# A change to a kernel

A Trainium2 kernel in raw Bass. Each change is traced through the code before it is run; then its result is given, and at the end why.

## The inputs

From the reference program:

~~~python
kernel_name = 'mk_adj_resnorm_d1_adj_r2_04494c'
_drawn_inputs = setup_inputs
def setup_inputs(seed: int=0):
    np.random.seed(seed)
    _w = jnp.asarray
    def _rec_inputs():
        import jax
        import jax.numpy as jnp
        _gk = jax.random.key(seed)
        x = -0.001003 + 1 * jax.random.normal(jax.random.fold_in(_gk, 1), (4096, 128), jnp.float32)
        _a = jax.random.bernoulli(jax.random.fold_in(_gk, 2), 0.00390625, (4096, 4096))
        adj = _a.astype(jnp.int32)
        return (x, adj)
    x, adj = _rec_inputs()
    def _L0_gnn_setup():
        import jax, jax.numpy as jnp
        import numpy as np
        IN_FEATURES = 128
        OUT_FEATURES = 128
        N_HEADS = 4
        N_HIDDEN = OUT_FEATURES // N_HEADS
        N_NODES = 3072
        SLOPE = 0.01
        MASK_VAL = -9000000000000000.0
        key = jax.random.key(seed)
        k1, k2, k3, k4 = jax.random.split(key, 4)
        h = jax.random.normal(k1, (N_NODES, IN_FEATURES), dtype=jnp.float32)
        adj_mat = jax.random.randint(k2, (N_NODES, N_NODES), 0, 2, dtype=jnp.int32)
        W = jax.random.normal(k3, (IN_FEATURES, N_HIDDEN * N_HEADS), dtype=jnp.float32) * (1.414 * np.sqrt(2.0 / (IN_FEATURES + N_HIDDEN * N_HEADS)))
        a = jax.random.normal(k4, (N_HEADS, 2 * N_HIDDEN, 1), dtype=jnp.float32) * (1.414 * np.sqrt(2.0 / (2 * N_HIDDEN + 1)))
        return {'h': h, 'adj_mat': adj_mat, 'W': W, 'a': a}
    _L0_gnn_all = _L0_gnn_setup()
    _L0_gnn_in = {k: v for k, v in _L0_gnn_all.items() if k in ('W', 'a')}
    del _L0_gnn_all
    return {'x': x, 'adj': adj, 'L0_gnn_W': _L0_gnn_in['W'], 'L0_gnn_a': _L0_gnn_in['a']}
def setup_inputs(seed=0):
    import zlib
    import numpy as np
    out = dict(_drawn_inputs(seed))
    spreads = {}
    factors = {}
    for name, (base, spread) in spreads.items():
        noise = np.random.default_rng([zlib.crc32(name.encode()), seed]).standard_normal(out[name].shape)
        drawn = base * np.exp(spread * noise) if base else spread * noise
        out[name] = jnp.asarray(drawn.astype(out[name].dtype))
    for name, factor in factors.items():
        out[name] = (out[name] * factor).astype(out[name].dtype)
    return out
~~~

## The kernel

This version passes the check below. Lines that stand in the diff are not repeated here, as marked.

~~~python
import concourse.bass as bass
from concourse import mybir
from contextlib import ExitStack
def graph_attention_residual_norm(
    nc: bass.Bass,
    x: bass.AP,
    adj: bass.AP,
    W: bass.AP,
    a: bass.AP,
    score_rows: bass.AP,
    out: bass.AP,
):
    fp32 = mybir.dt.float32
    bf16 = mybir.dt.bfloat16
    fp8 = mybir.dt.float8e4
    i32 = mybir.dt.int32
    u32 = mybir.dt.uint32
    u8 = mybir.dt.uint8
    ALU = mybir.AluOpType
    ACT = mybir.ActivationFunctionType
    AX = mybir.AxisListType
    N, F = x.shape
    H = a.shape[0]
    D = F // H
    K = D + 1
# ... lines 26 to 41 stand in the diff
    BANK = 512
    NB_ACC = NT // PER
    READS = NB_ACC // 2
    DVE_TILES = (1,)
    BY_MATMUL = (0, 1)
    ACT_STORES = tuple(range(0, STEPS, 2))
    CONVERT_SPAN = GROUPS - 8
    DVE_STORE_LAG, ACT_STORE_LAG = 4, 6
    JOIN_AT = 2
    FINISH_AT = (4, 6)
    X_AT = 10
    S4_AFTER = 8
    CONVERT_FIRST = 5
    BIG = float(2 ** 60)
    TINY = float(2.0 ** -100)
# ... lines 57 to 63 stand in the diff
    LATE_STORES = {0: (12, 13), 1: (14,), 2: (15,)}
    def dve_tiles(g):
        return DVE_TILES[g % len(DVE_TILES)]
    def j_by_matmul(g):
        return bool(BY_MATMUL[g % len(BY_MATMUL)])
    def act_stores(k):
        return k < STEPS or k % STEPS in ACT_STORES
    def stores_before(k, by_act):
        return sum(act_stores(i) == by_act for i in range(k))
    act_before = [0]
    dve_before = [0]
# ... lines 75 to 81 stand in the diff
        return ((s % H) * NB_ACC + j) % ACC
    def reads_before(s, j):
        had = [(s0, j0) for s0 in range(s) for j0 in range(NB_ACC) if bank_of(s0, j0) == bank_of(s, j)]
        return had[-1][0] * READS + had[-1][1] // 2 + 1 if had else None
    ctx = ExitStack()
    with ctx:
        def sb(name, shape, dt):
            return ctx.enter_context(nc.sbuf_tensor(name, shape, dt))
        def pb(name, shape, dt):
            return ctx.enter_context(nc.psum_tensor(name, shape, dt))
        def sem(name):
# ... lines 93 to 101 stand in the diff
        heads = sb("heads", [P, NT, H, K], fp32)
        joined = sb("joined", [P, NT, 2, K], fp32)
        y = sb("y", [P, NT, F], fp32)
        rden = sb("rden", [P, NT, H], fp32)
        stats = sb("stats", [P, NT, 6], fp32)
        moments = sb("moments", [P, NT, 2], fp32)
# ... lines 108 to 113 stand in the diff
        avec = sb("avec", [P, H, 2, D], fp32)
        wprod = sb("wprod", [P, H, 2, D], fp32)
        wa = sb("wa", [P, 2, H], fp32)
        wx = sb("wx", [P, H, K], fp32)
        xsum = sb("xsum", [P, XSUMS], fp32)
        sT = sb("sT", [P, N // P, H], fp32)
        t = sb("t", [P, T, H], fp32)
        tneg = sb("tneg", [P, T, H], fp32)
        tbig = sb("tbig", [P, T, H], fp32)
        eA = sb("eA", [P, T, H], fp32)
        eB = sb("eB", [P, T, H], fp32)
        ab = sb("ab", [P, N // P, H, 2], fp32)
        tmax = sb("tmax", [P, H], fp32)
        tcol = sb("tcol", [H, 1], fp32)
# ... lines 128 to 154 stand in the diff
        srow_in = [sem(f"srow_in{i}") for i in range(2)]
        s4_out, y_out = sem("s4_out"), sem("y_out")
        ident_ready, consts_ready = sem("ident_ready"), sem("consts_ready")
        pool_chain = sem("pool_chain")
        dve_chain = sem("dve_chain")
        wx_ready = sem("wx_ready")
        start_filled = sem("start_filled")
        start_read_act = sem("start_read_act")
        start_read_dve = sem("start_read_dve")
# ... lines 164 to 171 stand in the diff
        act_above, dve_above = sem("act_above"), sem("dve_above")
        i_ready, j_ready = sem("i_ready"), sem("j_ready")
        group_summed = sem("group_summed")
# ... lines 175 to 180 stand in the diff
            else:
                eng.wait_ge(start_read_act, u + 1 - sum(v < u for v in VECTOR_READS))
        def was_stored(eng, k):
            eng.wait_ge(stored_act if act_stores(k) else stored_dve, stores_before(k + 1, act_stores(k)))
        block = ctx.enter_context(nc.Block())
        x_tiles = x.rearrange("(b q r) f -> q b (r f)", q=P, r=R)
        x_rows = x.rearrange("(c j p) f -> c p j f", p=P, j=NT)
        out_rows = out.rearrange("(c j p) f -> c p j f", p=P, j=NT)
        @block.sync
        def _(sp):
            sp.dma_start(xq.rearrange("p b r f -> p b (r f)"), x_tiles).then_inc(x_in, 16)
            sp.dma_start(wraw[:, :], W).then_inc(w_in, 16)
            sp.dma_start(avec[:, :, :, :].rearrange("p h k d -> p (h k d)"),
                         a.rearrange("h e o -> (h e o)").partition_broadcast(P)).then_inc(a_in, 16)
            def load_adj(k):
                if k >= 2:
                    sp.wait_ge(rows_converted, k - 1)
                n, half = k // 2, k % 2
                sp.dma_start(adj_rows[:, k % 2, :],
                             adj[n * P:(n + 1) * P, half * HALF:(half + 1) * HALF]).then_inc(adj_in[k % 2], 16)
# ... lines 201 to 208 stand in the diff
                load_adj(k)
            start_was_read(sp, U_ST - 1)
            sp.dma_start(score_rows, s4).then_inc(s4_out, 16)
            load_adj(S4_AFTER)
            sp.wait_ge(s4_out, 16)
            load_srow(0)
            load_srow(1)
            sp.dma_start(y[:, :, :], x_rows[0]).then_inc(y_in, 16)
# ... lines 217 to 224 stand in the diff
                    if CONVERT_AT[i] == gc and k < NCH * STEPS:
                        load_adj(k)
                if gc == X_AT and c:
                    sp.wait_ge(y_normed, c)
                    sp.dma_start(out_rows[c - 1], y[:, :, :]).then_inc(y_out, 16)
                    sp.wait_ge(y_out, 16 * c)
                    sp.dma_start(y[:, :, :], x_rows[c]).then_inc(y_in, 16)
            sp.wait_ge(y_normed, NCH)
            sp.dma_start(out_rows[NCH - 1], y[:, :, :]).then_inc(y_out, 16)
            sp.wait_ge(y_out, 16 * NCH)
        @block.gpsimd
        def _(pool):
            made = [0]
            def link(ins):
                made[0] += 1
                ins.then_inc(pool_chain, 1)
                pool.wait_ge(pool_chain, made[0])
# ... lines 242 to 267 stand in the diff
                pool.tensor_tensor(rstd[:, :], rstd[:, :], power[:, :], ALU.pow).then_inc(rstd_ready, 1)
        @block.scalar
# ... lines 270 to 287 stand in the diff
                    store_edges(p // 4)
                    store_edges(p // 4 + 1)
# ... lines 290 to 318 stand in the diff
                    if STORE_AT[i] == gc and act_stores(STEPS + i):
                        store_edges((c + 1) * STEPS + i)
        @block.vector
        def _(dve):
            made = [0]
            def link(ins):
                made[0] += 1
                ins.then_inc(dve_chain, 1)
                dve.wait_ge(dve_chain, made[0])
            def convert(k):
                dve.wait_ge(adj_in[k % 2], 16 * (k // 2 + 1))
                if k >= 2:
                    dve.wait_ge(words_turned, k - 1)
                nc.vector.tensor_scalar(edge_rows[:, k % 2, :], adj_rows[:, k % 2, :], 0.0, EDGE,
# ... lines 333 to 346 stand in the diff
            w3 = wraw[:, :].rearrange("p (h d) -> p h d", h=H)
            link(nc.vector.tensor_tensor(wprod[:, :, :, :], w3.unsqueeze(2).broadcast_to([P, H, 2, D]),
                                         avec[:, :, :, :], ALU.mult))
            link(nc.vector.tensor_reduce(wa[:, :, :].rearrange("p k h -> p h k"), wprod[:, :, :, :], AX.X, ALU.add))
            nc.vector.tensor_copy(wx[:, :, 0:D], w3)
            nc.vector.tensor_copy(wx[:, :, D:K], wa[:, 1, :].unsqueeze(2)).then_inc(wx_ready, 1)
            for k in range(CONVERT_FIRST):
                convert(k)
            start_was_read(dve, U_MEAN - 1)
            link(nc.vector.tensor_copy(t[:, :, :], h1[:, :, :, D]))
            nc.vector.tensor_reduce(tmax[:, :], t[:, :, :].rearrange("p t h -> p h t"), AX.X,
                                    ALU.max).then_inc(tmax_ready, 1)
            nc.vector.memset(h1[:, :, :, D], 1.0)
            dve.wait_ge(consts_ready, 1)
            dve.wait_ge(start_filled, U_MEAN + 1)
# ... lines 362 to 369 stand in the diff
                                    ALU.mult).then_inc(tdiag_ready, 1)
# ... lines 371 to 376 stand in the diff
            dve.wait_ge(start_read_dve, len(VECTOR_READS))
            for to in (eA, eB):
                last = nc.vector.tensor_tensor(to[:, :, :], t[:, :, :],
                                               tall[:, :].unsqueeze(1).broadcast_to([P, T, H]), ALU.subtract)
            last.then_inc(exp_in, 1)
            start_was_read(dve, U_ST)
            link(nc.vector.tensor_tensor(sT[:, :, :], sT[:, :, :],
                                         tall[:, :].unsqueeze(1).broadcast_to([P, N // P, H]), ALU.add))
            nc.vector.tensor_scalar(ab[:, :, :, 0], sT[:, :, :], 0.99, 0.0, ALU.mult, ALU.min)
# ... lines 386 to 418 stand in the diff
                    dve.wait_ge(stored_act, stores_before(STEPS * (c + 1), True))
                    if c and stores_before(STEPS * (c + 1), False):
                        dve.wait_ge(stored_dve, stores_before(STEPS * (c + 1), False))
                if g == 0:
                    dve.wait_ge(a_split, H)
                    dve.wait_ge(b_split, H)
                if g >= ISLOTS:
                    dve.wait_ge(group_summed, g - ISLOTS + 1)
                nc.vector.scalar_tensor_tensor(imat[:, g % ISLOTS, :].bitcast(u32),
                                               above[:, g % CSLOTS, :].bitcast(u32), I_SHIFT,
# ... lines 429 to 435 stand in the diff
                    dve.wait_ge(group_summed, j_groups[n - JSLOTS] + 1)
                nc.vector.tensor_tensor(jmat[:, n % JSLOTS, :].bitcast(u32), imat[:, g % ISLOTS, :].bitcast(u32),
# ... lines 438 to 444 stand in the diff
                    nc.vector.tensor_reduce(joined[:, i * NT // READS:(i + 1) * NT // READS, :, :], view, AX.X,
                                            ALU.add).then_inc(sums_read, 1)
                dve.wait_ge(sums_read, (s + 1) * READS)
                if s == 0:
                    dve.wait_ge(exp_done, 3)
                rows = ab[:, c * NT:(c + 1) * NT, h, :]
                link(nc.vector.tensor_tensor(joined[:, :, :, :], joined[:, :, :, :],
                                             rows.unsqueeze(3).broadcast_to([P, NT, 2, K]), ALU.mult))
                link(nc.vector.tensor_tensor(heads[:, :, h, :], joined[:, :, 0, :], joined[:, :, 1, :], ALU.add))
            def finish(c, part):
                if part == 0:
                    link(nc.vector.reciprocal(rden[:, :, :], heads[:, :, :, D]))
                    link(nc.vector.tensor_tensor(heads[:, :, :, 0:D], heads[:, :, :, 0:D],
                                                 rden[:, :, :].unsqueeze(3).broadcast_to([P, NT, H, D]), ALU.mult))
                    dve.wait_ge(y_in, 16 * (c + 1))
                    y4 = y[:, :, :].rearrange("p j (h d) -> p j h d", h=H)
                    link(nc.vector.tensor_tensor(y4, y4, heads[:, :, :, 0:D], ALU.add))
                    for j in range(NT):
                        last = nc.vector.bn_stats(stats[:, j, :], y[:, j, :])
                    link(last)
                    for j in range(NT):
                        last = nc.vector.bn_aggr(moments[:, j, :], stats[:, j, :])
                    last.then_inc(moments_ready, 1)
                else:
                    dve.wait_ge(rstd_ready, c + 1)
                    for j in range(NT):
                        last = nc.vector.tensor_scalar(y[:, j, :], y[:, j, :], moments[:, j, 0:1], rstd[:, j:j + 1],
                                                       ALU.subtract, ALU.mult)
# ... lines 473 to 479 stand in the diff
                for i in range(STEPS if c + 1 < NCH else 0):
                    if STORE_AT[i] == gc and not act_stores(STEPS + i):
                        store_edges((c + 1) * STEPS + i)
                    if CONVERT_AT[i] == gc:
                        convert((c + 1) * STEPS + i)
                if b == JOIN_AT and s:
                    join(s - 1)
                if not j_by_matmul(g):
                    make_j(g)
                if c and gc in FINISH_AT:
                    finish(c - 1, FINISH_AT.index(gc))
            join(NCH * H - 1)
            finish(NCH - 1, 0)
            finish(NCH - 1, 1)
        @block.tensor
        def _(pe):
            def turn_words(k):
                pe.wait_ge(rows_converted, k + 1)
                if k >= 2:
# ... lines 499 to 506 stand in the diff
                    start_was_read(pe, u - ACC)
# ... lines 508 to 517 stand in the diff
                if p % 8 == 0:
# ... lines 519 to 528 stand in the diff
            nc.tensor.matmul(free_bank(U_MEAN)[0:XSUMS, 0:H * K], xsum[:, :],
                             wx[:, :, :].rearrange("p h k -> p (h k)"), start=True, stop=True).then_inc(start_filled, 1)
# ... lines 531 to 558 stand in the diff
                if not j_by_matmul(g):
                    pe.wait_ge(j_ready, j_before[g + 1])
                for j in range(NT):
                    bank = bank_of(s, j // PER)
                    if b == 0 and j % PER == 0:
                        had = reads_before(s, j // PER)
                        if had:
                            pe.wait_ge(sums_read, had)
                        nc.tensor.matmul(acc[:, bank, :, :], ones[:, :],
# ... lines 568 to 576 stand in the diff
                                             skip_group_check=True)
                            j_m = edges[:, c % 2, b, cols].bitcast(fp8)
                        else:
                            nc.tensor.matmul(to[:, 0:KP], i_m, weights[:, k, h, 0:KP], start=False, stop=False,
# ... lines 581 to 587 stand in the diff
    import concourse.bacc as bacc
    from concourse.bass_utils import run_bass_kernel_spmd
    nc = bacc.Bacc("TRN2", target_bir_lowering=False, num_devices=1)
    arrays = {"x": x, "adj": adj, "W": L0_gnn_W, "a": L0_gnn_a}
    arrays = {name: np.ascontiguousarray(value) for name, value in arrays.items()}
    args = [nc.dram_tensor(name, v.shape, mybir.dt.from_np(v.dtype), kind="ExternalInput").ap()
            for name, v in arrays.items()]
    heads = arrays["a"].shape[0]
    rows, features = arrays["x"].shape
    score_rows = nc.dram_tensor("score_rows", (heads, rows), mybir.dt.float32, kind="Internal").ap()
    out = nc.dram_tensor("out", (rows, features), mybir.dt.float32, kind="ExternalOutput").ap()
    graph_attention_residual_norm(nc, *args, score_rows, out)
    r = run_bass_kernel_spmd(nc, [arrays], core_ids=[0])
    return r.results[0]["out"]
~~~

## The check

Each version is built for the chip and then run in the instruction-level simulator with its race detector on. The run must end, and the outputs must be finite and agree with the reference within bounds. A version can fail by a data race, a semaphore race, a deadlock, NaN or inf, wrong values, a read of memory that it has not written, or a refusal by the build. The simulator fills memory that was never written with NaN and refuses most reads of bytes that still belong to an earlier tile.

## Change 1, to the kernel above

~~~diff
--- before.py
+++ after.py
@@ -26,16 +26,19 @@
     PARTS = 3
     KP = PARTS * K
     P = 128
-    R = 4
+    R = 2
     B = N // (P * R)
     T = B * R
+    GT = 4
+    GB = GT // R
+    G = T // GT
     CH = 1024
     NCH = N // CH
     NT = CH // P
     HB = B // 2
     HALF = N // 2
     STEPS = 2 * NT
-    GROUPS = H * B
+    GROUPS = H * G
     ALLG = NCH * GROUPS
     ACC = 6
     PER = 2
@@ -57,7 +60,7 @@
     EPS = 1e-5
     CSLOTS, ISLOTS, JSLOTS = 4, 3, 3
     EDGE, I_SHIFT = -0.125, 5
-    XSUMS = B
+    XSUMS = N // BANK
     CONVERT_AT = [i * CONVERT_SPAN // (STEPS - 1) for i in range(STEPS)]
     TURN_AT = [at + 1 for at in CONVERT_AT]
     STORE_AT = [at + (ACT_STORE_LAG if i in ACT_STORES else DVE_STORE_LAG) for i, at in enumerate(CONVERT_AT)]
@@ -75,7 +78,7 @@
     j_groups = [g for g in range(ALLG) if not j_by_matmul(g)]
     j_before = [0]
     for g in range(ALLG):
-        act_before.append(act_before[-1] + R - dve_tiles(g))
+        act_before.append(act_before[-1] + GT - dve_tiles(g))
         dve_before.append(dve_before[-1] + dve_tiles(g))
         j_before.append(j_before[-1] + (not j_by_matmul(g)))
     def bank_of(s, j):
@@ -93,9 +96,9 @@
             return ctx.enter_context(nc.semaphore(name))
         adj_rows = sb("adj_rows", [P, 2, HALF], i32)
         edge_rows = sb("edge_rows", [P, 2, HALF], fp8)
-        edges = sb("edges", [P, 2, B, CH * R], u8)
-        above = sb("above", [P, CSLOTS, CH * R], u8)
-        ij = sb("ij", [P, ISLOTS + JSLOTS, CH * R], u8)
+        edges = sb("edges", [P, 2, G, GB * CH * R], u8)
+        above = sb("above", [P, CSLOTS, GB * CH * R], u8)
+        ij = sb("ij", [P, ISLOTS + JSLOTS, GB * CH * R], u8)
         imat, jmat = ij[:, 0:ISLOTS, :], ij[:, ISLOTS:, :]
         weights = sb("weights", [P, T + 1, H, 2 * KP], bf16)
         srow = sb("srow", [P, 2, CH], fp32)
@@ -108,6 +111,7 @@
         rstd = sb("rstd", [P, NT], fp32)
         power = sb("power", [P, NT], fp32)
         ident = sb("ident", [P, P], fp32)
+        ident16 = sb("ident16", [P, P], bf16)
         ones = sb("ones", [P, P], bf16)
         onesf = sb("onesf", [H, P], fp32)
         wraw = sb("wraw", [P, F], fp32)
@@ -128,27 +132,40 @@
         tdiag = sb("tdiag", [H, H], fp32)
         tall = sb("tall", [P, H], fp32)
         meanw = sb("meanw", [P, H, K], fp32)
-        split_a = sb("split_a", [P, T + 1, K], fp32)
+        split = sb("split", [P, T * K], fp32)
         ij32 = ij[:, :, :].rearrange("p s c -> p (s c)").bitcast(fp32)
         h1 = ij32[:, 0:T * H * K].rearrange("p (t h k) -> p t h k", t=T, h=H)
-        split_b = ij32[:, T * H * K:T * H * K + (T + 1) * K].rearrange("p (t k) -> p t k", k=K)
-        early = edges[:, 1, :, :].rearrange("p b c -> p (b c)").bitcast(fp32)
+        late_above = above[:, CSLOTS - 3:, :].rearrange("p s c -> p (s c)").bitcast(fp32)[:, 0:2 * T * K].rearrange(
+            "p (z c) -> p z c", z=2)
+        def split_a(h):
+            return late_above[:, h % 2, :].rearrange("p (t k) -> p t k", k=K)
+        def split_b(h):
+            at = (split[:, :], ij32[:, T * H * K:T * H * K + T * K])[h % 2]
+            return at.rearrange("p (t k) -> p t k", k=K)
+        def part_of(h, side, part):
+            return weights[:, 0:T, h, side * KP + part * K:side * KP + (part + 1) * K]
+        early = edges[:, 1, :, :].rearrange("p g c -> p (g c)").bitcast(fp32)
         xq = early[:, 0:T * F].rearrange("p (b r f) -> p b r f", b=B, r=R)
         xT = early[:, T * F:2 * T * F]
         s4 = early[0:H, 0:N]
         acc_all = pb("acc_all", [P, ACC, PER, BANK // PER], fp32)
         acc = acc_all[:, :, :, 0:2 * KP]
-        tr = [pb(f"tr{i}", [P, BANK], fp32) for i in range(2)]
+        tr = [pb(f"tr{i}", [P, 2 * BANK], bf16) for i in range(2)]
+        def columns(i, j):
+            first = (i // R) * CH * R + i % R
+            if j is None:
+                return slice(first, first + CH * R - R + 1, R)
+            return slice(first + j * P * R, first + (j + 1) * P * R - R + 1, R)
         def start_bank(u):
             return acc_all[:, u % ACC, :, :].rearrange("p j c -> p (j c)")
         U_XT = 0
-        U_PROJ = U_XT + B
+        U_PROJ = U_XT + N // BANK
         U_MEAN = U_PROJ + T // 2
         U_TMAX = U_MEAN + 1
-        U_S4 = U_TMAX + 1
+        U_TALL = U_TMAX + 1
+        U_S4 = U_TALL + 1
         U_ST = U_S4 + N // BANK
-        U_TALL = U_ST + 1
-        U_ALL = U_TALL + 1
+        U_ALL = U_ST + 1
         VECTOR_READS = (U_MEAN, U_TMAX, U_TALL)
         x_in, w_in, a_in, y_in = sem("x_in"), sem("w_in"), sem("a_in"), sem("y_in")
         adj_in = [sem(f"adj_in{i}") for i in range(2)]
@@ -164,8 +181,13 @@
         tmax_ready, tdiag_ready = sem("tmax_ready"), sem("tdiag_ready")
         t_ready = sem("t_ready")
         exp_in, exp_done = sem("exp_in"), sem("exp_done")
-        mean_ready = sem("mean_ready")
+        a_residual1, a_residual2 = sem("a_residual1"), sem("a_residual2")
+        b_product = sem("b_product")
+        b_residual1, b_residual2 = sem("b_residual1"), sem("b_residual2")
+        b_high = sem("b_high")
+        a_middle, b_middle = sem("a_middle"), sem("b_middle")
         a_split, b_split = sem("a_split"), sem("b_split")
+        mean_split = sem("mean_split")
         rows_converted = sem("rows_converted")
         words_turned = sem("words_turned")
         stored_act, stored_dve = sem("stored_act"), sem("stored_dve")
@@ -175,6 +197,10 @@
         sums_read = sem("sums_read")
         rden_ready, added = sem("rden_ready"), sem("added")
         moments_ready, rstd_ready, y_normed = sem("moments_ready"), sem("rstd_ready"), sem("y_normed")
+        def store_place(k):
+            c, n, half = k // STEPS, k // 2 % NT, k % 2
+            blocks = edges[:, c % 2, :, :].rearrange("p g (b x) -> p (g b) x", b=GB)
+            return blocks[:, half * HB:(half + 1) * HB, n * P * R:(n + 1) * P * R]
         def start_was_read(eng, u):
             if u in VECTOR_READS:
                 eng.wait_ge(start_read_dve, sum(v <= u for v in VECTOR_READS))
@@ -201,8 +227,8 @@
             def load_srow(s):
                 c, h = s // H, s % H
                 if s >= 2:
-                    sp.wait_ge(act_above, act_before[(s - 1) * B])
-                    sp.wait_ge(dve_above, dve_before[(s - 1) * B])
+                    sp.wait_ge(act_above, act_before[(s - 1) * G])
+                    sp.wait_ge(dve_above, dve_before[(s - 1) * G])
                 sp.dma_start(srow[:, s % 2, :],
                              score_rows[h, c * CH:(c + 1) * CH].partition_broadcast(P)).then_inc(srow_in[s % 2], 16)
             for k in range(S4_AFTER):
@@ -217,8 +243,8 @@
             for k in range(S4_AFTER + 1, STEPS + 2):
                 load_adj(k)
             for g in range(ALLG):
-                c, gc, s = g // GROUPS, g % GROUPS, g // B
-                if g % B == 0 and s >= 1 and s + 1 < NCH * H:
+                c, gc, s = g // GROUPS, g % GROUPS, g // G
+                if g % G == 0 and s >= 1 and s + 1 < NCH * H:
                     load_srow(s + 1)
                 for i in range(STEPS):
                     k = (c + 1) * STEPS + i + 2
@@ -242,26 +268,25 @@
             link(pool.memset(ident[:, :], 0.0))
             pool.affine_select(out=ident[:, :], in_=ident[:, :], compare_op=ALU.not_equal, fill=1.0,
                                base=0, pattern=[[-1, P]], channel_multiplier=1).then_inc(ident_ready, 1)
+            pool.wait_ge(ident_ready, 1)
+            link(pool.tensor_copy(ident16[:, :], ident[:, :]))
             link(pool.memset(ones[:, :], 1.0))
             link(pool.memset(power[:, :], -0.5))
             link(pool.memset(meanw[:, :, :], 0.0))
             pool.memset(onesf[:, :], 1.0).then_inc(consts_ready, 1)
             pool.wait_ge(exp_done, 2)
             link(pool.tensor_scalar(eB[:, :, :], eB[:, :, :], -1.0, 0.0, ALU.mult, ALU.add))
-            for h in range(H):
-                w = weights[:, :, h, KP:2 * KP].rearrange("p t (c k) -> p t c k", k=K)
-                if h:
-                    pool.wait_ge(b_split, h)
-                link(pool.tensor_tensor(split_b[:, 0:T, :], h1[:, :, h, :],
-                                        eB[:, :, h:h + 1].broadcast_to([P, T, K]), ALU.mult))
-                if h == 0:
-                    pool.wait_ge(mean_ready, 1)
-                link(pool.tensor_copy(split_b[:, T, :], meanw[:, h, :]))
-                link(pool.tensor_copy(w[:, :, 0, :], split_b))
-                link(pool.tensor_tensor(split_b, split_b, w[:, :, 0, :], ALU.subtract))
-                link(pool.tensor_copy(w[:, :, 1, :], split_b))
-                link(pool.tensor_tensor(split_b, split_b, w[:, :, 1, :], ALU.subtract))
-                pool.tensor_copy(w[:, :, 2, :], split_b).then_inc(b_split, 1)
+            for pair in range(0, H, 2):
+                for h in (pair, pair + 1):
+                    if h >= 2:
+                        pool.wait_ge(b_split, h - 1)
+                    pool.tensor_tensor(split_b(h), h1[:, :, h, :],
+                                       eB[:, :, h:h + 1].broadcast_to([P, T, K]), ALU.mult).then_inc(b_product, 1)
+                for part in range(2):
+                    for h in (pair, pair + 1):
+                        pool.wait_ge((b_high, b_middle)[part], h + 1)
+                        pool.tensor_tensor(split_b(h), split_b(h), part_of(h, 1, part),
+                                           ALU.subtract).then_inc((b_residual1, b_residual2)[part], 1)
             for c in range(NCH):
                 pool.wait_ge(moments_ready, c + 1)
                 link(pool.tensor_scalar(rstd[:, :], moments[:, :, 1], 1.0, EPS, ALU.mult, ALU.add))
@@ -270,18 +295,18 @@
         def _(act):
             def store_edges(k):
                 act.wait_ge(words_turned, k + 1)
-                c, n, half = k // STEPS, k // 2 % NT, k % 2
+                c = k // STEPS
                 if k == STEPS + min(ACT_STORES, default=0):
                     act.wait_ge(start_filled, U_ALL)
                     act.wait_ge(s4_out, 16)
                 if c >= 2:
                     act.wait_ge(group_summed, (c - 1) * GROUPS)
-                to = edges[:, c % 2, half * HB:(half + 1) * HB, n * P * R:(n + 1) * P * R].bitcast(fp32)
-                act.copy(to, tr[k % 2][:, :].rearrange("p (b n) -> p b n", b=HB)).then_inc(stored_act, 1)
-            for k in range(B):
+                act.copy(store_place(k).bitcast(fp32), tr[k % 2][:, :].bitcast(fp32).rearrange("p (b n) -> p b n", b=HB)
+                         ).then_inc(stored_act, 1)
+            for k in range(N // BANK):
                 act.wait_ge(start_filled, U_XT + k + 1)
-                nc.scalar.activation(xT[:, k * BANK:(k + 1) * BANK].rearrange("f (q r) -> f r q", r=R),
-                                     start_bank(U_XT + k).rearrange("f (r q) -> f r q", r=R), ACT.Identity,
+                nc.scalar.activation(xT[:, k * BANK:(k + 1) * BANK].rearrange("f (b q r) -> f b r q", b=GB, r=R),
+                                     start_bank(U_XT + k).rearrange("f (b r q) -> f b r q", b=GB, r=R), ACT.Identity,
                                      accum_out=xsum[:, k:k + 1]).then_inc(start_read_act, 1)
             for p in range(T // 2):
                 if p % 8 == 0:
@@ -290,29 +315,44 @@
                 act.wait_ge(start_filled, U_PROJ + p + 1)
                 act.copy(h1[:, 2 * p:2 * p + 2, :, :].rearrange("p t h k -> p (t h k)"),
                          start_bank(U_PROJ + p)[:, 0:2 * H * K]).then_inc(start_read_act, 1)
+            act.wait_ge(exp_in, 1)
+            nc.scalar.activation(eA[:, :, :], eA[:, :, :], ACT.Exp).then_inc(exp_done, 1)
+            nc.scalar.activation(eB[:, :, :], eB[:, :, :], ACT.Exp, scale=0.01).then_inc(exp_done, 1)
             for k in range(N // BANK):
                 act.wait_ge(start_filled, U_S4 + k + 1)
                 act.copy(s4[:, k * BANK:(k + 1) * BANK], start_bank(U_S4 + k)[0:H, :]).then_inc(start_read_act, 1)
+                if k % 4 == 3:
+                    store_edges(4 + k // 2 - 1)
+                    store_edges(4 + k // 2)
             act.wait_ge(start_filled, U_ST + 1)
             act.copy(sT[:, :, :].rearrange("p i h -> p (i h)"),
                      start_bank(U_ST)[:, 0:(N // P) * H]).then_inc(start_read_act, 1)
-            act.wait_ge(exp_in, 1)
-            nc.scalar.activation(eA[:, :, :], eA[:, :, :], ACT.Exp).then_inc(exp_done, 1)
-            nc.scalar.activation(eB[:, :, :], eB[:, :, :], ACT.Exp, scale=0.01).then_inc(exp_done, 1)
-            act.wait_ge(exp_in, 2)
-            nc.scalar.activation(ab[:, :, :, :], ab[:, :, :, :], ACT.Exp).then_inc(exp_done, 1)
-            for k in range(4, min(LATE_STORES[0])):
+            early_stores = list(range(8, min(LATE_STORES[0])))
+            for pair in range(0, H, 2):
+                for part in range(PARTS):
+                    for h in (pair, pair + 1):
+                        if part:
+                            act.wait_ge((a_residual1, a_residual2)[part - 1], h + 1)
+                            act.copy(part_of(h, 0, part), split_a(h)).then_inc((a_middle, a_split)[part - 1], 1)
+                        act.wait_ge((b_product, b_residual1, b_residual2)[part], h + 1)
+                        act.copy(part_of(h, 1, part), split_b(h)).then_inc((b_high, b_middle, b_split)[part], 1)
+                    if early_stores and part == 1:
+                        store_edges(early_stores.pop(0))
+                if pair == 0:
+                    act.wait_ge(exp_in, 2)
+                    nc.scalar.activation(ab[:, :, :, :], ab[:, :, :, :], ACT.Exp).then_inc(exp_done, 1)
+            for k in early_stores:
                 store_edges(k)
             act.wait_ge(t_ready, 1)
             for g in range(ALLG):
-                c, gc, h, b, s = g // GROUPS, g % GROUPS, g // B % H, g % B, g // B
+                c, gc, h, b, s = g // GROUPS, g % GROUPS, g // G % H, g % G, g // G
                 if b == 0:
                     act.wait_ge(srow_in[s % 2], 16 * (s // 2 + 1))
                 if g >= CSLOTS:
                     act.wait_ge(i_ready, g - CSLOTS + 1)
-                for r in range(R - dve_tiles(g)):
-                    nc.scalar.activation(above[:, g % CSLOTS, r:CH * R:R], srow[:, s % 2, :], ACT.Sigmoid,
-                                         bias=tbig[:, b * R + r, h:h + 1], scale=BIG).then_inc(act_above, 1)
+                for i in range(GT - dve_tiles(g)):
+                    nc.scalar.activation(above[:, g % CSLOTS, columns(i, None)], srow[:, s % 2, :], ACT.Sigmoid,
+                                         bias=tbig[:, b * GT + i, h:h + 1], scale=BIG).then_inc(act_above, 1)
                 for k in LATE_STORES.get(g, ()):
                     store_edges(k)
                 for i in range(STEPS if c + 1 < NCH else 0):
@@ -333,14 +373,13 @@
                                         ALU.is_gt, ALU.mult, saturate=False).then_inc(rows_converted, 1)
             def store_edges(k):
                 dve.wait_ge(words_turned, k + 1)
-                c, n, half = k // STEPS, k // 2 % NT, k % 2
+                c = k // STEPS
                 if c == 1:
                     dve.wait_ge(start_filled, U_ALL)
                     dve.wait_ge(s4_out, 16)
                 if c >= 2:
                     dve.wait_ge(group_summed, (c - 1) * GROUPS)
-                to = edges[:, c % 2, half * HB:(half + 1) * HB, n * P * R:(n + 1) * P * R].bitcast(u32)
-                nc.vector.tensor_copy(to, tr[k % 2][:, :].bitcast(u32).rearrange("p (b n) -> p b n", b=HB)
+                nc.vector.tensor_copy(store_place(k).bitcast(u32), tr[k % 2][:, :].bitcast(u32).rearrange("p (b n) -> p b n", b=HB)
                                       ).then_inc(stored_dve, 1)
             dve.wait_ge(w_in, 16)
             dve.wait_ge(a_in, 16)
@@ -362,8 +401,7 @@
             link(nc.vector.tensor_scalar(meanw[0:XSUMS, :, :].rearrange("p h k -> p (h k)"),
                                          start_bank(U_MEAN)[0:XSUMS, 0:H * K], TINY, None,
                                          ALU.mult))
-            nc.vector.memset(meanw[0:XSUMS, :, D], TINY * (N // XSUMS)).then_inc(mean_ready, 1)
-            dve.wait_ge(mean_ready, 1)
+            link(nc.vector.memset(meanw[0:XSUMS, :, D], TINY * (N // XSUMS)))
             dve.wait_ge(start_filled, U_TMAX + 1)
             link(nc.vector.tensor_reduce(tcol[:, :], start_bank(U_TMAX)[0:H, 0:P], AX.X, ALU.max))
             nc.vector.tensor_scalar(tdiag[:, :], ident[0:H, 0:H], tcol[:, :], None,
@@ -371,6 +409,12 @@
             dve.sem_inc(start_read_dve, 2)
             nc.vector.tensor_scalar(tneg[:, :, :], t[:, :, :], -1.0, None, ALU.mult)
             nc.vector.tensor_scalar(tbig[:, :, :], t[:, :, :], BIG, None, ALU.mult).then_inc(t_ready, 1)
+            both = weights[:, T, :, :].rearrange("p h (z c k) -> p h z c k", z=2, k=K)
+            for part in range(PARTS):
+                link(nc.vector.tensor_copy(both[:, :, :, part, :], meanw[:, :, :].unsqueeze(2).broadcast_to([P, H, 2, K])))
+                if part < PARTS - 1:
+                    link(nc.vector.tensor_tensor(meanw[:, :, :], meanw[:, :, :], both[:, :, 0, part, :], ALU.subtract))
+            nc.vector.sem_inc(mean_split, 1)
             convert(CONVERT_FIRST)
             dve.wait_ge(start_filled, U_TALL + 1)
             nc.vector.tensor_copy(tall[:, :], start_bank(U_TALL)[:, 0:H]).then_inc(start_read_dve, 1)
@@ -386,33 +430,39 @@
             nc.vector.tensor_scalar(ab[:, :, :, 1], sT[:, :, :], -0.99, 0.0, ALU.mult,
                                     ALU.min).then_inc(exp_in, 1)
             def compare(g):
-                h, b, s = g // B % H, g % B, g // B
+                h, b, s = g // G % H, g % G, g // G
                 n = dve_tiles(g)
                 if n and b < 2:
                     dve.wait_ge(srow_in[s % 2], 16 * (s // 2 + 1))
                 if n and g >= CSLOTS:
                     dve.wait_ge(i_ready, g - CSLOTS + 1)
-                for r in range(R - n, R):
-                    nc.vector.tensor_scalar(above[:, g % CSLOTS, r:CH * R:R], srow[:, s % 2, :],
-                                            tneg[:, b * R + r, h:h + 1], None, ALU.is_ge).then_inc(dve_above, 1)
+                for i in range(GT - n, GT):
+                    nc.vector.tensor_scalar(above[:, g % CSLOTS, columns(i, None)], srow[:, s % 2, :],
+                                            tneg[:, b * GT + i, h:h + 1], None, ALU.is_ge).then_inc(dve_above, 1)
             dve.wait_ge(exp_done, 1)
-            for h in range(H):
-                w = weights[:, :, h, 0:KP].rearrange("p t (c k) -> p t c k", k=K)
-                if h:
-                    dve.wait_ge(a_split, h)
-                nc.vector.tensor_tensor(split_a[:, 0:T, :], h1[:, :, h, :],
-                                        eA[:, :, h:h + 1].broadcast_to([P, T, K]), ALU.mult)
-                link(nc.vector.tensor_copy(split_a[:, T, :], meanw[:, h, :]))
-                link(nc.vector.tensor_copy(w[:, :, 0, :], split_a[:, :, :]))
-                link(nc.vector.tensor_tensor(split_a[:, :, :], split_a[:, :, :], w[:, :, 0, :], ALU.subtract))
-                link(nc.vector.tensor_copy(w[:, :, 1, :], split_a[:, :, :]))
-                link(nc.vector.tensor_tensor(split_a[:, :, :], split_a[:, :, :], w[:, :, 1, :], ALU.subtract))
-                nc.vector.tensor_copy(w[:, :, 2, :], split_a[:, :, :]).then_inc(a_split, 1)
-                left = STEPS - CONVERT_FIRST - 1
-                for k in range(left * h // H, left * (h + 1) // H):
-                    convert(CONVERT_FIRST + 1 + k)
+            todo = list(range(CONVERT_FIRST + 1, STEPS))
+            for pair in range(0, H, 2):
+                for h in (pair, pair + 1):
+                    if h >= 2:
+                        dve.wait_ge(a_split, h - 1)
+                    link(nc.vector.tensor_tensor(split_a(h), h1[:, :, h, :],
+                                                 eA[:, :, h:h + 1].broadcast_to([P, T, K]), ALU.mult))
+                    link(nc.vector.tensor_copy(part_of(h, 0, 0), split_a(h)))
+                    nc.vector.tensor_tensor(split_a(h), split_a(h), part_of(h, 0, 0),
+                                            ALU.subtract).then_inc(a_residual1, 1)
+                convert(todo.pop(0))
+                convert(todo.pop(0))
+                for h in (pair, pair + 1):
+                    dve.wait_ge(a_middle, h + 1)
+                    nc.vector.tensor_tensor(split_a(h), split_a(h), part_of(h, 0, 1),
+                                            ALU.subtract).then_inc(a_residual2, 1)
+                convert(todo.pop(0))
+                if pair == 0:
+                    convert(todo.pop(0))
+            for k in todo:
+                convert(k)
             def make_i(g):
-                c, b = g // GROUPS, g % B
+                c, b = g // GROUPS, g % G
                 dve.wait_ge(act_above, act_before[g + 1])
                 dve.wait_ge(dve_above, dve_before[g + 1])
                 if g % GROUPS == 0:
@@ -429,7 +479,7 @@
                                                edges[:, c % 2, b, :].bitcast(u32), ALU.logical_shift_left,
                                                ALU.bitwise_and).then_inc(i_ready, 1)
             def make_j(g):
-                c, b = g // GROUPS, g % B
+                c, b = g // GROUPS, g % G
                 n = j_before[g]
                 dve.wait_ge(i_ready, g + 1)
                 if n >= JSLOTS:
@@ -438,7 +488,7 @@
                                         edges[:, c % 2, b, :].bitcast(u32), ALU.bitwise_xor).then_inc(j_ready, 1)
             def join(s):
                 c, h = s // H, s % H
-                dve.wait_ge(group_summed, (s + 1) * B)
+                dve.wait_ge(group_summed, (s + 1) * G)
                 for i in range(READS):
                     first = bank_of(s, 2 * i)
                     view = acc[:, first:first + 2, :, :].rearrange("p b j (z c k) -> p (b j) z k c", z=2, k=K)
@@ -473,7 +523,7 @@
                     last.then_inc(y_normed, 1)
             compare(0)
             for g in range(ALLG):
-                c, gc, b, s = g // GROUPS, g % GROUPS, g % B, g // B
+                c, gc, b, s = g // GROUPS, g % GROUPS, g % G, g // G
                 if g + 1 < ALLG:
                     compare(g + 1)
                 make_i(g)
@@ -499,8 +549,8 @@
                     was_stored(pe, k - 2)
                 for b in range(HB):
                     last = nc.tensor.transpose(tr[k % 2][:, b * P:(b + 1) * P],
-                                               edge_rows[:, k % 2, b * P * R:(b + 1) * P * R].bitcast(fp32),
-                                               ident[:, :])
+                                               edge_rows[:, k % 2, b * P * R:(b + 1) * P * R].bitcast(bf16),
+                                               ident16[:, :])
                 last.then_inc(words_turned, 1)
             def free_bank(u):
                 if u >= ACC:
@@ -508,10 +558,10 @@
                 return start_bank(u)
             pe.wait_ge(ident_ready, 1)
             pe.wait_ge(x_in, 16)
-            for k in range(B):
+            for k in range(N // BANK):
                 to = free_bank(U_XT + k)
-                for r in range(R):
-                    last = nc.tensor.transpose(to[:, r * P:(r + 1) * P], xq[:, k, r, :], ident[:, :])
+                for i in range(GT):
+                    last = nc.tensor.transpose(to[:, i * P:(i + 1) * P], xq[:, k * GB + i // R, i % R, :], ident[:, :])
                 last.then_inc(start_filled, 1)
             pe.wait_ge(wx_ready, 1)
             for p in range(T // 2):
@@ -519,10 +569,10 @@
                     turn_words(p // 4)
                     turn_words(p // 4 + 1)
                 to = free_bank(U_PROJ + p)
-                start_was_read(pe, U_XT + min(p // 2, B - 1))
+                start_was_read(pe, U_XT + p // 2)
                 for z in range(2):
                     k = 2 * p + z
-                    nodes = xT[:, (k // R) * BANK + k % R:(k // R + 1) * BANK:R]
+                    nodes = xT[:, (k // R) * P * R + k % R:(k // R + 1) * P * R:R]
                     last = nc.tensor.matmul(to[:, z * H * K:(z + 1) * H * K], nodes,
                                             wx[:, :, :].rearrange("p h k -> p (h k)"), start=True, stop=True)
                 last.then_inc(start_filled, 1)
@@ -531,28 +581,33 @@
             to = free_bank(U_TMAX)
             pe.wait_ge(tmax_ready, 1)
             nc.tensor.transpose(to[0:H, 0:P], tmax[:, :], ident[:, :]).then_inc(start_filled, 1)
+            to = free_bank(U_TALL)
+            pe.wait_ge(tdiag_ready, 1)
+            pe.wait_ge(consts_ready, 1)
+            nc.tensor.matmul(to[:, 0:H], onesf[:, :], tdiag[:, :], start=True, stop=True).then_inc(start_filled, 1)
             for k in range(N // BANK):
                 nc.tensor.matmul(free_bank(U_S4 + k)[0:H, :], wa[:, 0, :], xT[:, k * BANK:(k + 1) * BANK],
                                  start=True, stop=True).then_inc(start_filled, 1)
+                if k % 4 == 3:
+                    turn_words(4 + k // 2 - 1)
+                    turn_words(4 + k // 2)
             to = free_bank(U_ST)
             for i in range(N // P):
                 last = nc.tensor.matmul(to[:, i * H:(i + 1) * H], xT[:, i * P:(i + 1) * P], wa[:, 0, :],
                                         start=True, stop=True)
             last.then_inc(start_filled, 1)
-            to = free_bank(U_TALL)
-            pe.wait_ge(tdiag_ready, 1)
-            pe.wait_ge(consts_ready, 1)
-            nc.tensor.matmul(to[:, 0:H], onesf[:, :], tdiag[:, :], start=True, stop=True).then_inc(start_filled, 1)
-            for k in range(4, STEPS):
+            for k in range(8, STEPS):
                 turn_words(k)
             for u in range(U_ALL - ACC, U_ALL):
                 start_was_read(pe, u)
             for g in range(ALLG):
-                c, gc, h, b, s = g // GROUPS, g % GROUPS, g // B % H, g % B, g // B
+                c, gc, h, b, s = g // GROUPS, g % GROUPS, g // G % H, g % G, g // G
                 for i in range(STEPS if c + 1 < NCH else 0):
                     if TURN_AT[i] == gc:
                         turn_words((c + 1) * STEPS + i)
                 if b == 0 and c == 0:
+                    if h == 0:
+                        pe.wait_ge(mean_split, 1)
                     pe.wait_ge(a_split, h + 1)
                     pe.wait_ge(b_split, h + 1)
                 pe.wait_ge(i_ready, g + 1)
@@ -568,9 +623,9 @@
                                          weights[:, T, h, :].unsqueeze(1).broadcast_to([P, PER, 2 * KP]),
                                          start=True, stop=False, skip_group_check=True)
                     to = acc[:, bank, j % PER, :]
-                    for r in range(R):
-                        k = b * R + r
-                        cols = slice(j * P * R + r, (j + 1) * P * R, R)
+                    for i in range(GT):
+                        k = b * GT + i
+                        cols = columns(i, j)
                         i_m = imat[:, g % ISLOTS, cols].bitcast(fp8)
                         if j_by_matmul(g):
                             nc.tensor.matmul(to, i_m, weights[:, k, h, :], start=False, stop=False,
@@ -581,7 +636,7 @@
                                              skip_group_check=True)
                             j_m = jmat[:, j_before[g] % JSLOTS, cols].bitcast(fp8)
                         last = nc.tensor.matmul(to[:, KP:2 * KP], j_m, weights[:, k, h, KP:2 * KP], start=False,
-                                                stop=(b == B - 1 and r == R - 1), skip_group_check=True)
+                                                stop=(b == G - 1 and i == GT - 1), skip_group_check=True)
                 last.then_inc(group_summed, 1)
 def kernel(x, adj, L0_gnn_W, L0_gnn_a):
     import numpy as np
~~~

### Trace

1. Hunks in order.
- Constants: R 4→2, so B=16 and T=32; new GT=4, GB=2, G=8; GROUPS=32, ALLG=128.
- XSUMS=8; act_before counts GT.
- edges, above and ij are reshaped to rows of GB·CH·R=4096 bytes.
- New ident16 (bf16) and split; split_a moves into the last three slots of above; split_b alternates between split and ij32.
- tr becomes [P,1024] bf16; new columns(); U_TALL moves before U_S4.
- New semaphores for the split; store_place(); load_srow and the loops over g use G.
- Pool: builds ident16 and works on the b splits in pairs.
- ACT: new xT shape, exps moved up, store_edges inside the s4 loop, casts.
- DVE: store, mean split, paired a split, converts from a list `todo`.
- PE: bf16 transposes, TALL moved up, turn_words inside the s4 loop, GT loops.

2. Sizes. A row of edges is 2·1024·2=4096 bytes, as before. late_above: 3·4096/4=3072 fp32, with 2·32·33=2112 used. ij32: 6·4096/4=6144, with 4224+1056=5280 used. tr: 1024 bf16 = 2 KiB, one bank each, so 6+2=8 banks. early: 8192 fp32, with xq and xT taking 4096 each. All fit.

3. Does columns() stay in bounds? i=0..3 gives first=0, 1, 2048, 2049. With j=None and i=3 the slice is 2049:4096:2, 1024 elements. With j=7 and i=3 it is 2049+1792=3841 to 4096, 128 elements. The layout agrees with store_place: block g·2+i//2, byte node·2+r. The weight index k=4b+i means block k//2 and r=k%2, the same pairing as x's "(b q r)".

4. Do the bytes survive a bf16 transpose? An edge is -0.125, 0xA0 in fp8; no edge is 0·(-0.125)=-0, 0x80. The pairs 0x8080, 0x80A0, 0xA080 and 0xA0A0 all have a nonzero exponent, so none is subnormal. A page of the Trainium skill (PSUM) says that transposes write the input dtype uncast and that a 2-byte transpose lands right with unit step and aligned even runs. Each output here is 128 columns from a multiple of 128. The operands edge_rows and ident16 are both bf16. The values are right, provided that ident16 is there.

5. Who writes ident16, and what orders the first read after it? Pool:
`affine_select(...).then_inc(ident_ready, 1)`, `pool.wait_ge(ident_ready, 1)`, `link(pool.tensor_copy(ident16[:, :], ident[:, :]))`.
So ident_ready reaches 1 before the copy starts, and the copy increments only pool_chain. PE begins with `pe.wait_ge(ident_ready, 1)` and `pe.wait_ge(x_in, 16)`, does the xT transposes with ident, waits for wx_ready, and at p=0 calls turn_words(0), which reads ident16. Before that read PE waits for rows_converted≥1; k=0 needs no was_stored.

6. Could another wait carry the order? The later Pool signal is consts_ready, after the linked copy. PE waits for it only at `pe.wait_ge(consts_ready, 1)` in the TALL part, after p=15. DVE waits for consts_ready only after its five first converts. convert(0) has behind it adj_in, w_in, a_in and dve_chain. wx_ready comes from DVE before any Pool wait. ACT's writes of xT follow start_filled only. No chain runs from the ident16 copy to turn_words(0) or turn_words(1). The calls at p=8 (words 2 and 3) need rows_converted 3 and 4 and ACT stores, none with a Pool signal either. In time the small copy probably finishes before x and adj have landed, so the data would be right, but nothing orders the write with PE's read. This is a race on ident16.

7. xT and projection. The XT bank k holds (b r q), and ACT writes "f b r q" into columns b·256+2q+r. Projection p=0 reads 0:256:2 and 1:256:2, inside xT bank 0; p=15 reads block 15, inside bank 7, with `start_was_read(pe, U_XT + p // 2)`. Closed.

8. Units: U_PROJ=8, U_MEAN=24, U_TMAX=25, U_TALL=26, U_S4=27, U_ST=35, U_ALL=36. free_bank(32) waits for unit 26, i.e. start_read_dve≥3: `sem_inc(..., 2)` plus the tall copy. That copy needs start_filled≥27 and convert(5), which needs words_turned≥4. turn_words 0 to 3 were issued at p=0 and p=8, so this moves.

9. The turn_words calls in the s4 loop. k=3 gives 4+1-1=4 and 5. They need rows_converted 5 and 6, from convert(0..4) and `convert(CONVERT_FIRST)`. k=7 gives 4+3-1=6 and 7, and turn_words(6) needs rows_converted≥7, so convert(6). Where is convert(6)? It is the first of `todo = list(range(CONVERT_FIRST + 1, STEPS))`, popped inside the pair loop. Before it DVE executes `start_was_read(dve, U_ST)`, i.e. start_read_act≥36-3=33.

10. ACT's increments are 8 for xT, 16 for the projection, 8 for s4 and 1 for sT: 33 only with the sT copy. That copy waits for start_filled≥36, and PE makes fill 36 after turn_words(6) and (7). So PE waits for convert(6), DVE waits for ACT's sT read, and ACT waits for word 6 in its own store_edges(6). The cycle has no exit: rows_converted stops at 6. This is a certain deadlock, later in the program than step 6.

11. Remaining places. part_of covers tiles 0..T-1 and the mean split fills tile T, guarded by mean_split. split_a(2) waits for a_split≥1, and split_b(2) for b_split≥1. DVE's compare(0) touches slot 0, outside the last three. None of this is reached.

12. Weighing. Two faults stand. The ident16 read at turn_words(0) has no order with Pool's copy under any schedule, and it executes early, at p=0. The deadlock needs PE to get to k=7 of the s4 loop, long after. A detector that follows semaphore order should stop at the first. Should it judge by actual overlap in time, the run would go on and hang at turn_words(6). The forecast is a failure, first as a data race on ident16, with the hang as the alternative.

Verdict before the run: it fails with a data race (chance of passing: 2 in 100).

### Result

The version failed with a data race.

~~~text
RaceCondition: Single-core race (core 0)
READ(ident16) without proper synchronization with prior op WRITE(ident16) which is Pool instruction #8, but this READ is only synchronized with Pool instructions through #7.
Prior Instruction I-252 :  PL TensorCopy wait:S[ident_ready]>=1 out=[dt.bfloat16@ident16_set:[[128, 128], [1, 128]]] in=[dt.float32@ident_set:[[128, 128], [1, 128]]]  update:S[pool_chain]++1
Current Instruction I-2680 :  PE Matmult wait:S[rows_converted]>=1 out=[dt.bfloat16@tr0_set:[[1024, 128], [1, 128]]] in=[dt.bfloat16@ident16_set:[[128, 128], [1, 128]], dt.bfloat16@edge_rows_set:[[2048, 128], [1, 128]]] start_tensor_calc=True stop_tensor_calc=True is_transpose=True tile_size=(128, 128) tile_position=(0, 0) 
~~~

## Trying a fix

Steps 5 and 6 found this: Pool #8 is the linked `ident16` copy, and ident_ready≥1 covers Pool only through #7; PE I-2680 in `turn_words(0)` adds only rows_converted≥1. Step 10's hang lies behind it, so words 6 and 7 must be converted before DVE waits for `U_ST`.

~~~diff
--- before.py
+++ after.py
@@ -270,5 +270,5 @@
                                base=0, pattern=[[-1, P]], channel_multiplier=1).then_inc(ident_ready, 1)
             pool.wait_ge(ident_ready, 1)
-            link(pool.tensor_copy(ident16[:, :], ident[:, :]))
+            pool.tensor_copy(ident16[:, :], ident[:, :]).then_inc(ident_ready, 1)
             link(pool.memset(ones[:, :], 1.0))
             link(pool.memset(power[:, :], -0.5))
@@ -424,4 +424,6 @@
                                                tall[:, :].unsqueeze(1).broadcast_to([P, T, H]), ALU.subtract)
             last.then_inc(exp_in, 1)
+            for k in range(CONVERT_FIRST + 1, CONVERT_FIRST + 3):
+                convert(k)
             start_was_read(dve, U_ST)
             link(nc.vector.tensor_tensor(sT[:, :, :], sT[:, :, :],
@@ -441,5 +443,5 @@
                                             tneg[:, b * GT + i, h:h + 1], None, ALU.is_ge).then_inc(dve_above, 1)
             dve.wait_ge(exp_done, 1)
-            todo = list(range(CONVERT_FIRST + 1, STEPS))
+            todo = list(range(CONVERT_FIRST + 3, STEPS))
             for pair in range(0, H, 2):
                 for h in (pair, pair + 1):
@@ -557,5 +559,5 @@
                     start_was_read(pe, u - ACC)
                 return start_bank(u)
-            pe.wait_ge(ident_ready, 1)
+            pe.wait_ge(ident_ready, 2)
             pe.wait_ge(x_in, 16)
             for k in range(N // BANK):
~~~

PE now waits for the increment of the `ident16` copy itself. `convert(6)` and `convert(7)` need words_turned 5 and 6, which the calls at k=3 supply from converts already made, so fill 36 can follow. `todo` holds eight words for seven pops. Later converts run two words earlier; each still needs only stores that ACT makes without waiting on them. A third fault hidden behind both is the main risk, which leaves a pass likely but not sure. Chance of passing: 80 in 100.

The patched version passed the check.

The pass confirms that both mends, in four hunks, together clear the race and let the program end; it was not run on a chip. No run tested either mend alone. "must be converted" holds only while PE and ACT handle words 6 and 7 ahead of `U_ST`; moving those calls would also do. The patch cures and keeps the change, though `convert(6)` and `convert(7)` now precede the `sT` work and the second `exp_in`.

## Why change 1 failed

The deciding rule is the Trainium skill's (architecture page): engines run in parallel and only semaphores order them, so a signal raised for the source says nothing of a copy made from it later. Before the change PE transposed with `ident`, whose own write raises `ident_ready`.

The second fault's rule: a wait placed ahead of a producer in one engine's stream must not depend, through other engines, on that producer. Before the change PE and ACT handled words 4 and up after `U_ST` and `sT`.

On a chip the missing order is real, but the DMAs and DVE work behind `rows_converted` probably outlast one small copy, so wrong data is possible rather than shown (not run).

The trace in hindsight. The forecast was right, and steps 5 and 6 decided it. The result settles step 12's doubt: the checker goes by semaphore order.

The deadlock of steps 8 to 10 recounts as they say, but no run reached it; the patched version makes the two converts ahead of the wait.

Step 11 names only `compare(0)` for DVE. `compare(1)` writes slot 1, which `late_above` covers, before `make_i(0)`. In the patched version it is ordered indirectly: `convert(15)` waits for 14 turned words, word 13 waits for 12 ACT stores, and ACT makes `store_edges(11)` after its last `a_split` copy.

To carry over. When a change derives a second constant from one already signalled, check that a wait at or before its first reader on each other engine counts, directly or through a chain of waits, a signal raised after the new write, not only after the source's write. Where a trace finds a later deadlock too, mend it with the first fault.
